# Reworked opening of a GNN layer kernel: first adjacency units loaded in uneven pieces, first-branch products taken from unsplit fp32 data, and the split work of the first units reordered across the engines

A Trainium2 kernel in raw Bass, reviewed for correctness before it was run.

## The reference

~~~python
import numpy as np
import jax
import jax.numpy as jnp
def _softmax(x, axis=-1):
    return jax.nn.softmax(x, axis=axis)
def _gelu(x):
    return jax.nn.gelu(x, approximate=True)
def _silu(x):
    return jax.nn.silu(x)
def _sigmoid(x):
    return jax.nn.sigmoid(x)
def _layernorm(x, axis=-1, eps=1e-05):
    m = jnp.mean(x, axis=axis, keepdims=True)
    v = jnp.var(x, axis=axis, keepdims=True)
    return (x - m) / jnp.sqrt(v + eps)
def _scatter_add(tgt, idx, src, axis=0):
    return tgt.at[idx].add(src)
def _segment_sum(src, seg, n):
    return jax.ops.segment_sum(src, seg, n)
kernel_name = 'mk_adj_preln_d1_adj_r2_e95156'
def setup_inputs(seed: int=0):
    np.random.seed(seed)
    _w = jnp.asarray
    def _rec_inputs():
        import jax
        import jax.numpy as jnp
        _gk = jax.random.key(seed)
        x = -0.0005207 + 1.001 * jax.random.normal(jax.random.fold_in(_gk, 1), (4096, 128), jnp.float32)
        _w = (1.0 + jnp.arange(4096, dtype=jnp.float32)) ** (-0.5)
        _w = _w / _w.mean()
        _pij = jnp.clip(0.000488281 * _w[:, None] * _w[None, :], 0.0, 1.0)
        _a = jax.random.uniform(jax.random.fold_in(_gk, 2), (4096, 4096)) < _pij
        _a = jnp.logical_or(_a, jnp.eye(4096, dtype=bool))
        _af = _a.astype(jnp.float32)
        _af = _af * jax.random.uniform(jax.random.fold_in(_gk, 3), (4096, 4096), jnp.float32, 0.05, 1)
        adj = _af
        return (x, adj)
    x, adj = _rec_inputs()
    def _L0_gnn_setup():
        import jax, jax.numpy as jnp
        import numpy as np
        N = 4096
        D = 128
        L = 3
        def _cxin_conv(x, a, eps, W, b):
            ax = a @ x
            h = ax + (1.0 + eps[0]) * ax
            for i in range(L):
                h = jax.nn.relu(h @ W[i].T + b[i])
            return h
        key = jax.random.key(seed)
        ks = jax.random.split(key, 8)
        s = 1.0 / np.sqrt(D)
        return {'x1': jax.random.normal(ks[0], (N, D), jnp.float32), 'x2': jax.random.normal(ks[1], (N, D), jnp.float32), 'G1': jax.random.uniform(ks[2], (N, N), jnp.float32), 'G2': jax.random.uniform(ks[3], (N, N), jnp.float32), 'eps1': jnp.zeros((1,), jnp.float32), 'eps2': jnp.zeros((1,), jnp.float32), 'W1': jax.random.normal(ks[4], (L, D, D), jnp.float32) * s, 'b1': jnp.zeros((L, D), jnp.float32), 'W2': jax.random.normal(ks[5], (L, D, D), jnp.float32) * s, 'b2': jnp.zeros((L, D), jnp.float32), 'Wm': jax.random.normal(ks[6], (D, 2 * D), jnp.float32) * (1.0 / np.sqrt(2 * D)), 'bm': jnp.zeros((D,), jnp.float32)}
    _L0_gnn_all = _L0_gnn_setup()
    _L0_gnn_in = {k: v for k, v in _L0_gnn_all.items() if k in ('x2', 'eps1', 'eps2', 'W1', 'b1', 'W2', 'b2', 'Wm', 'bm')}
    del _L0_gnn_all
    return {'x': x, 'adj': adj, 'L0_gnn_x2': _L0_gnn_in['x2'], 'L0_gnn_eps1': _L0_gnn_in['eps1'], 'L0_gnn_eps2': _L0_gnn_in['eps2'], 'L0_gnn_W1': _L0_gnn_in['W1'], 'L0_gnn_b1': _L0_gnn_in['b1'], 'L0_gnn_W2': _L0_gnn_in['W2'], 'L0_gnn_b2': _L0_gnn_in['b2'], 'L0_gnn_Wm': _L0_gnn_in['Wm'], 'L0_gnn_bm': _L0_gnn_in['bm']}
def reference(x, adj, L0_gnn_x2, L0_gnn_eps1, L0_gnn_eps2, L0_gnn_W1, L0_gnn_b1, L0_gnn_W2, L0_gnn_b2, L0_gnn_Wm, L0_gnn_bm):
    import jax
    import jax.numpy as jnp
    def _L0_gnn_ref(x1, x2, G1, G2, eps1, eps2, W1, b1, W2, b2, Wm, bm):
        import jax, jax.numpy as jnp
        import numpy as np
        N = 4096
        D = 128
        L = 3
        def _cxin_conv(x, a, eps, W, b):
            ax = a @ x
            h = ax + (1.0 + eps[0]) * ax
            for i in range(L):
                h = jax.nn.relu(h @ W[i].T + b[i])
            return h
        out1 = _cxin_conv(x1, G1, eps1, W1, b1)
        out2 = _cxin_conv(x2, G2, eps2, W2, b2)
        merged = jnp.concatenate((out1, out2), axis=1)
        return merged @ Wm.T + bm
    h = jnp.maximum(_layernorm(x, axis=-1), 0.0)
    x = x + _L0_gnn_ref(h, L0_gnn_x2, adj, adj, L0_gnn_eps1, L0_gnn_eps2, L0_gnn_W1, L0_gnn_b1, L0_gnn_W2, L0_gnn_b2, L0_gnn_Wm, L0_gnn_bm)
    return x
_drawn_inputs = setup_inputs
def setup_inputs(seed=0):
    import zlib
    import numpy as np
    out = dict(_drawn_inputs(seed))
    spreads = {'L0_gnn_b1': (0.0, 0.1), 'L0_gnn_b2': (0.0, 0.1), 'L0_gnn_bm': (0.0, 0.1)}
    factors = {}
    for name, (base, spread) in spreads.items():
        noise = np.random.default_rng([zlib.crc32(name.encode()), seed]).standard_normal(out[name].shape)
        drawn = base * np.exp(spread * noise) if base else spread * noise
        out[name] = jnp.asarray(drawn.astype(out[name].dtype))
    for name, factor in factors.items():
        out[name] = (out[name] * factor).astype(out[name].dtype)
    return out
~~~

## The kernel before

This version passed the check below.

~~~python
from contextlib import ExitStack
import concourse.bass as bass
from concourse import mybir
def gnn_layer_kernel(nc, adj_tiles, adj_first, x_tiles, x2_tiles, x_t, w_t, bias_t, eps, out_t):
    F32 = mybir.dt.float32
    F32R = mybir.dt.float32r
    ALU = mybir.AluOpType
    ACT = mybir.ActivationFunctionType
    UNITS_ALL, P, UNIT_COLS = adj_tiles.shape
    D = x_t.shape[0]
    N = x_t.shape[1]
    CW = 512
    JB = UNIT_COLS // CW
    CHUNKS = N // CW
    U = UNITS_ALL // CHUNKS
    BLOCKS = N // P
    RING = 4
    LAYERS = 3
    STEPS = LAYERS + 1
    MATS = 2 * LAYERS + 2
    LN_EPS = 1e-5
    BRANCH_ORDER = (1, 0)
    FIRST_BRANCH = BRANCH_ORDER[0]
    assert U % RING == 0 and U == 8
    FINE_LOADS = 2
    FINE_SIGNALS = JB - 1
    X_SLOTS = 4
    WARM_UP = 15
    FILLERS = 2
    OPENING = [(u, c) for u in range(U - 2) for c in range(2)]
    OPENING += [(u, c) for c in range(2) for u in (U - 2, U - 1)]
    USED_AFTER = [OPENING.index((U - 1, c)) + 1 for c in range(2)]
    TURN = 2
    LAYER_AFTER = {1: 0, 3: 1, 5: 2}
    MERGE_AFTER = 6
    OPERAND_AFTER = {1: 0, 3: 1, 5: 2, 7: 3}
    TURN_LAYER_AFTER = {0: (0, 2), 2: (1, 0), 3: (1, 1), 4: (1, 2)}
    TURN_MERGE_AFTER = {1: 0, 5: 1}
    TURN_OPERAND_AFTER = {3: (0, 2), 4: (0, 3), 5: (1, 0), 6: (1, 1), 7: (1, 2)}
    LAST = CHUNKS - 1
    LAST_LAYER_AFTER = {0: 0, 1: 1, 2: 2}
    LAST_MERGE_AFTER = 3
    LAST_OPERAND_AFTER = {1: 0, 3: 1, 4: 2, 5: 3}
    SPLIT_FROM = 4
    ACT_QUARTERS, DVE_QUARTERS = (0, 2), (1, 3)
    QUARTERS = 4
    QUARTER = CW // QUARTERS
    with ExitStack() as ctx:
        def sb(name, shape, dt=F32):
            return ctx.enter_context(nc.sbuf_tensor(name, shape, dt))
        def bank(name):
            return ctx.enter_context(nc.psum_tensor(name, [P, CW], F32))
        def sem(name):
            return ctx.enter_context(nc.semaphore(name))
        adj_raw = sb("adj_raw", [P, RING, UNIT_COLS])
        adj_hi = sb("adj_hi", [P, RING, UNIT_COLS], F32R)
        adj_lo = sb("adj_lo", [P, RING, UNIT_COLS], F32R)
        feat_hi = sb("feat_hi", [P, 2, BLOCKS, D], F32R)
        feat_lo = sb("feat_lo", [P, 2, BLOCKS, D], F32R)
        x_rows = sb("x_rows", [P, X_SLOTS, JB, D])
        x2_rows = sb("x2_rows", [P, X_SLOTS, JB, D])
        stats = sb("stats", [P, JB, 6])
        mean_var = sb("mean_var", [P, JB, 2])
        var_eps = sb("var_eps", [P, JB])
        std = sb("std", [P, JB])
        rstd0 = sb("rstd0", [P, JB])
        newton = sb("newton", [P, JB])
        rstd = sb("rstd", [P, JB])
        shift = sb("shift", [P, JB])
        w_raw = sb("w_raw", [P, MATS, D])
        w_hi = sb("w_hi", [P, MATS, D], F32R)
        w_lo = sb("w_lo", [P, MATS, D], F32R)
        bias = sb("bias", [P, MATS - 1])
        eps_sb = sb("eps_sb", [P, 2])
        ax_scale = sb("ax_scale", [P, 2])
        root_of_zero = sb("root_of_zero", [P, 1])
        zeros = sb("zeros", [P, CW], mybir.dt.bfloat16)
        act_f = sb("act_f", [P, 2, CW])
        act_hi = sb("act_hi", [P, 2, CW], F32R)
        act_lo = sb("act_lo", [P, 2, CW], F32R)
        x_res = sb("x_res", [P, CW])
        y_sb = sb("y_sb", [P, CW])
        acc = [bank(f"acc{b}") for b in range(2)]
        hidden = [bank(f"hidden{b}") for b in range(2)]
        merged = bank("merged")
        second_acc = [bank(f"second_acc{b}") for b in range(2)]
        hidden_quarter = [hidden[0], second_acc[0], hidden[1], second_acc[1]]
        merged_pair = [merged, bank("merged_pair")]
        raw_loaded = [sem(f"raw_loaded{s}") for s in range(RING)]
        fine_loaded = [sem(f"fine_loaded{s}") for s in range(FINE_LOADS * FINE_SIGNALS)]
        x_loaded = [sem(f"x_loaded{s}") for s in range(X_SLOTS)]
        x2_loaded = [sem(f"x2_loaded{s}") for s in range(X_SLOTS)]
        w_loaded = sem("w_loaded")
        bias_loaded = sem("bias_loaded")
        eps_loaded = sem("eps_loaded")
        res_loaded = sem("res_loaded")
        out_stored = sem("out_stored")
        hi_made = sem("hi_made")
        lo_made = sem("lo_made")
        fine_hi_made = sem("fine_hi_made")
        fine_lo_made = sem("fine_lo_made")
        zeros_made = sem("zeros_made")
        unit_used = sem("unit_used")
        stats_step = sem("stats_step")
        var_made = sem("var_made")
        std_made = sem("std_made")
        rstd_made = sem("rstd_made")
        feat1_hi_made = sem("feat1_hi_made")
        relu_made = sem("relu_made")
        feat2_hi_made = sem("feat2_hi_made")
        feat1_lo_made = sem("feat1_lo_made")
        feat2_lo_made = sem("feat2_lo_made")
        w_hi_made = sem("w_hi_made")
        w_lo_made = sem("w_lo_made")
        scale_made = sem("scale_made")
        first_acc_done = sem("first_acc_done")
        hidden_done = [sem(f"hidden_done{b}") for b in range(2)]
        act_hi_made = [sem(f"act_hi_made{b}") for b in range(2)]
        act_f_made = [sem(f"act_f_made{b}") for b in range(2)]
        act_lo_made = [sem(f"act_lo_made{b}") for b in range(2)]
        merged_done = sem("merged_done")
        y_made = sem("y_made")
        quarter_f_made = [sem(f"quarter_f_made{q}") for q in range(QUARTERS)]
        quarter_done = [sem(f"quarter_done{q}") for q in range(QUARTERS)]
        pair_y_made = [sem(f"pair_y_made{p}") for p in range(2)]
        pair_stored = [sem(f"pair_stored{p}") for p in range(2)]
        def f32(ap):
            return ap.bitcast(F32)
        def quarter(q):
            return slice(q * QUARTER, (q + 1) * QUARTER)
        def pair(p):
            return slice(2 * p * QUARTER, 2 * (p + 1) * QUARTER)
        first, late = BRANCH_ORDER
        block = ctx.enter_context(nc.Block())
        @block.sync
        def _(sp):
            def load_unit(c, u):
                sp.wait_ge(lo_made, c * U + (u + 1 - RING))
                sp.dma_start(adj_raw[:, u % RING, :], adj_tiles[c * U + u]).then_inc(raw_loaded[u % RING], 16)
            def load_x(u):
                if u >= X_SLOTS:
                    sp.wait_ge(feat1_lo_made, u + 1 - X_SLOTS)
                sp.dma_start(x_rows[:, u % X_SLOTS], x_tiles[u]).then_inc(x_loaded[u % X_SLOTS], 16)
            def load_x2(u):
                if u >= X_SLOTS:
                    sp.wait_ge(feat2_lo_made, u + 1 - X_SLOTS)
                sp.dma_start(x2_rows[:, u % X_SLOTS], x2_tiles[u]).then_inc(x2_loaded[u % X_SLOTS], 16)
            for s, (u, c) in enumerate(OPENING):
                if c == 0:
                    load_x2(u)
                    load_x(u)
                if s < FINE_LOADS:
                    for j in range(JB):
                        cols = slice(j * CW, (j + 1) * CW)
                        done = fine_loaded[s * FINE_SIGNALS + j] if j < FINE_SIGNALS else raw_loaded[s]
                        sp.dma_start(adj_raw[:, s, cols], adj_first[s * JB + j]).then_inc(done, 16)
                else:
                    if s >= RING:
                        sp.wait_ge(lo_made, s + 1 - RING)
                    sp.dma_start(adj_raw[:, s % RING, :], adj_tiles[c * U + u]).then_inc(raw_loaded[s % RING], 16)
                if s == len(OPENING) - 4:
                    sp.dma_start(w_raw[:, :, :], w_t).then_inc(w_loaded, 16)
                    sp.dma_start(bias[:, :], bias_t).then_inc(bias_loaded, 16)
                    sp.dma_start(eps_sb[:, :], eps.partition_broadcast(P)).then_inc(eps_loaded, 16)
            with sp.Fori(TURN, CHUNKS) as c:
                for u in range(U):
                    load_unit(c, u)
            sp.wait_ge(pair_y_made[0], 1)
            sp.dma_start(out_t[:, N - CW:N - 2 * QUARTER], y_sb[:, pair(0)]).then_inc(pair_stored[0], 16)
            sp.wait_ge(pair_stored[0], 16)
            sp.wait_ge(pair_stored[1], 16)
        @block.gpsimd
        def _(pool):
            for u in range(U):
                rows = slice(u * JB, (u + 1) * JB)
                pool.wait_ge(x2_loaded[u % X_SLOTS], 16 * (u // X_SLOTS + 1))
                pool.wait_ge(feat2_hi_made, u + 1)
                nc.gpsimd.tensor_tensor(feat_lo[:, 1, rows, :], x2_rows[:, u % X_SLOTS], f32(feat_hi[:, 1, rows, :]),
                                        ALU.subtract).then_inc(feat2_lo_made, 1)
                pool.wait_ge(feat1_hi_made, u + 1)
                pool.wait_ge(relu_made, u + 1)
                nc.gpsimd.tensor_tensor(feat_lo[:, 0, rows, :], x_rows[:, u % X_SLOTS], f32(feat_hi[:, 0, rows, :]),
                                        ALU.subtract).then_inc(feat1_lo_made, 1)
            pool.dma_start(x_res[:, :], x_t[:, 0:CW]).then_inc(res_loaded, 16)
            with pool.Fori(0, CHUNKS - 1) as c:
                pool.wait_ge(y_made, c + 1)
                pool.dma_start(out_t[:, bass.ds(c * CW, CW)], y_sb[:, :]).then_inc(out_stored, 16)
                pool.wait_ge(out_stored, 16 * (c + 1))
                pool.dma_start(x_res[:, :], x_t[:, bass.ds(c * CW + CW, CW)]).then_inc(res_loaded, 16)
            pool.wait_ge(out_stored, 16 * (CHUNKS - 1))
        @block.scalar
        def _(act):
            def high_of_unit(c, u):
                act.wait_ge(raw_loaded[u % RING], 16 * (c * (U // RING) + (u // RING + 1)))
                act.wait_ge(unit_used, c * U + (u + 1 - RING))
                nc.scalar.activation(adj_hi[:, u % RING, :], adj_raw[:, u % RING, :], ACT.Copy).then_inc(hi_made, 1)
            def source(m, k, b):
                if k > 0:
                    act.wait_ge(hidden_done[b], m * LAYERS + k)
                    return hidden[b], dict(func=ACT.Relu, bias=bias[:, b * LAYERS + k - 1:b * LAYERS + k])
                if b == FIRST_BRANCH:
                    act.wait_ge(first_acc_done, m + 1)
                else:
                    act.wait_ge(unit_used, USED_AFTER[m] if isinstance(m, int) and m < TURN else m * U + U)
                if isinstance(m, int) and m == 1:
                    act.wait_ge(merged_done, 1)
                return (second_acc if isinstance(m, int) and m == 1 else acc)[b], dict(func=ACT.Identity, scale=ax_scale[:, b:b + 1])
            def branch_operand(m, k, b):
                src, how = source(m, k, b)
                nc.scalar.activation(act_hi[:, b, :], src[:, :], **how).then_inc(act_hi_made[b], 1)
                nc.scalar.activation(act_f[:, b, :], src[:, :], **how).then_inc(act_f_made[b], 1)
            def operand(m, k):
                for b in BRANCH_ORDER:
                    branch_operand(m, k, b)
            def fine_high(s, j):
                cols, last = slice(j * CW, (j + 1) * CW), j == FINE_SIGNALS
                act.wait_ge(raw_loaded[s] if last else fine_loaded[s * FINE_SIGNALS + j], 16)
                nc.scalar.activation(adj_hi[:, s, cols], adj_raw[:, s, cols], ACT.Copy).then_inc(
                    hi_made if last else fine_hi_made, 1)
            def high_of_opening(s):
                if s < FINE_LOADS:
                    for j in range(JB):
                        fine_high(s, j)
                    return
                act.wait_ge(raw_loaded[s % RING], 16 * (s // RING + 1))
                if s >= RING:
                    act.wait_ge(unit_used, s + 1 - RING)
                nc.scalar.activation(adj_hi[:, s % RING, :], adj_raw[:, s % RING, :], ACT.Copy).then_inc(hi_made, 1)
            def high_of_x2(u):
                act.wait_ge(x2_loaded[u % X_SLOTS], 16 * (u // X_SLOTS + 1))
                nc.scalar.activation(feat_hi[:, 1, u * JB:(u + 1) * JB, :], x2_rows[:, u % X_SLOTS],
                                     ACT.Copy).then_inc(feat2_hi_made, 1)
            def std_of_x(u):
                act.wait_ge(var_made, u + 1)
                nc.scalar.activation(std[:, :], var_eps[:, :], ACT.Sqrt).then_inc(std_made, 1)
            def rectify(u):
                act.wait_ge(rstd_made, u + 1)
                for j in range(JB):
                    xs = x_rows[:, u % X_SLOTS, j, :]
                    last = nc.scalar.activation(xs, xs, ACT.Relu, bias=shift[:, j:j + 1], scale=rstd[:, j:j + 1])
                last.then_inc(relu_made, 1)
                act.wait_ge(relu_made, u + 1)
                nc.scalar.activation(feat_hi[:, 0, u * JB:(u + 1) * JB, :], x_rows[:, u % X_SLOTS],
                                     ACT.Copy).then_inc(feat1_hi_made, 1)
            act.wait_ge(zeros_made, 1)
            nc.scalar.activation(root_of_zero[:, :], zeros[:, 0:1], ACT.Sqrt)
            for u in range(U - 2):
                high_of_x2(u)
                std_of_x(u)
                high_of_opening(2 * u)
                high_of_opening(2 * u + 1)
                rectify(u)
            for u in (U - 2, U - 1):
                high_of_x2(u)
                std_of_x(u)
                high_of_opening(OPENING.index((u, 0)))
                rectify(u)
            for u in (U - 2, U - 1):
                high_of_opening(OPENING.index((u, 1)))
            act.wait_ge(w_loaded, 16)
            nc.scalar.activation(w_hi[:, :, :], w_raw[:, :, :], ACT.Copy).then_inc(w_hi_made, 1)
            act.wait_ge(bias_loaded, 16)
            act.wait_ge(scale_made, 1)
            branch_operand(0, 0, first)
            high_of_unit(TURN, 0)
            branch_operand(0, 0, late)
            high_of_unit(TURN, 1)
            operand(0, 1)
            for u in range(2, U):
                high_of_unit(TURN, u)
                if u in TURN_OPERAND_AFTER:
                    operand(*TURN_OPERAND_AFTER[u])
            operand(1, STEPS - 1)
            with act.Fori(TURN + 1, LAST) as c:
                for u in range(U):
                    high_of_unit(c, u)
                    if u in OPERAND_AFTER:
                        operand(c - 1, OPERAND_AFTER[u])
            for u in range(U):
                high_of_unit(LAST, u)
                if u in LAST_OPERAND_AFTER:
                    operand(LAST - 1, LAST_OPERAND_AFTER[u])
            for k in range(STEPS):
                branch_operand(LAST, k, first)
            act.wait_ge(unit_used, CHUNKS * U)
            for q in range(QUARTERS):
                nc.scalar.activation(act_f[:, late, quarter(q)], acc[late][:, quarter(q)], ACT.Identity,
                                     scale=ax_scale[:, late:late + 1]).then_inc(quarter_f_made[q], 1)
            for l in range(LAYERS):
                for q in ACT_QUARTERS:
                    act.wait_ge(quarter_done[q], l + 1)
                    nc.scalar.activation(act_f[:, late, quarter(q)], hidden_quarter[q][:, 0:QUARTER], ACT.Relu,
                                         bias=bias[:, late * LAYERS + l:late * LAYERS + l + 1]).then_inc(
                                             quarter_f_made[q], 1)
            act.wait_ge(pair_y_made[1], 1)
            act.dma_start(out_t[:, N - 2 * QUARTER:N], y_sb[:, pair(1)]).then_inc(pair_stored[1], 16)
            act.wait_ge(pair_stored[1], 16)
        @block.vector
        def _(dve):
            chain = [0]
            def step(ins):
                chain[0] += 1
                ins.then_inc(stats_step, 1)
                dve.wait_ge(stats_step, chain[0])
            def low_of_unit(c, u):
                dve.wait_ge(raw_loaded[u % RING], 16 * (c * (U // RING) + (u // RING + 1)))
                dve.wait_ge(hi_made, c * U + (u + 1))
                dve.wait_ge(unit_used, c * U + (u + 1 - RING))
                nc.vector.tensor_tensor(adj_lo[:, u % RING, :], adj_raw[:, u % RING, :], f32(adj_hi[:, u % RING, :]),
                                        ALU.subtract).then_inc(lo_made, 1)
            def low_of_branch(m, k, b):
                dve.wait_ge(act_hi_made[b], m * STEPS + (k + 1))
                dve.wait_ge(act_f_made[b], m * STEPS + (k + 1))
                nc.vector.tensor_tensor(act_lo[:, b, :], act_f[:, b, :], f32(act_hi[:, b, :]),
                                        ALU.subtract).then_inc(act_lo_made[b], 1)
            def low_of_operand(m, k):
                for b in BRANCH_ORDER:
                    low_of_branch(m, k, b)
            def result(m):
                dve.wait_ge(merged_done, m + 1)
                dve.wait_ge(res_loaded, 16 * (m + 1))
                nc.vector.scalar_tensor_tensor(y_sb[:, :], merged[:, :], bias[:, MATS - 2:MATS - 1], x_res[:, :],
                                               ALU.add, ALU.add).then_inc(y_made, 1)
            def variances(u):
                dve.wait_ge(x_loaded[u % X_SLOTS], 16 * (u // X_SLOTS + 1))
                for j in range(JB):
                    last = nc.vector.bn_stats(stats[:, j, :], x_rows[:, u % X_SLOTS, j, :])
                step(last)
                for j in range(JB):
                    last = nc.vector.bn_aggr(mean_var[:, j, :], stats[:, j, :])
                step(last)
                nc.vector.tensor_scalar(var_eps[:, :], mean_var[:, :, 1], LN_EPS, None, ALU.add).then_inc(var_made, 1)
            def scale_and_shift(u):
                r0, nt = rstd0[:, :], newton[:, :]
                dve.wait_ge(std_made, u + 1)
                step(nc.vector.reciprocal(r0, std[:, :]))
                step(nc.vector.tensor_tensor(nt, r0, r0, ALU.mult))
                step(nc.vector.scalar_tensor_tensor(nt, nt, -0.5, var_eps[:, :], ALU.mult, ALU.mult))
                step(nc.vector.scalar_tensor_tensor(rstd[:, :], nt, 1.5, r0, ALU.add, ALU.mult))
                nc.vector.scalar_tensor_tensor(shift[:, :], mean_var[:, :, 0], -1.0, rstd[:, :],
                                               ALU.mult, ALU.mult).then_inc(rstd_made, 1)
            def fine_low(s, j):
                cols, last = slice(j * CW, (j + 1) * CW), j == FINE_SIGNALS
                dve.wait_ge(raw_loaded[s] if last else fine_loaded[s * FINE_SIGNALS + j], 16)
                if last:
                    dve.wait_ge(hi_made, s + 1)
                else:
                    dve.wait_ge(fine_hi_made, s * FINE_SIGNALS + j + 1)
                nc.vector.tensor_tensor(adj_lo[:, s, cols], adj_raw[:, s, cols], f32(adj_hi[:, s, cols]),
                                        ALU.subtract).then_inc(lo_made if last else fine_lo_made, 1)
            def low_of_opening(s):
                if s < FINE_LOADS:
                    for j in range(JB):
                        fine_low(s, j)
                    return
                dve.wait_ge(raw_loaded[s % RING], 16 * (s // RING + 1))
                dve.wait_ge(hi_made, s + 1)
                if s >= RING:
                    dve.wait_ge(unit_used, s + 1 - RING)
                nc.vector.tensor_tensor(adj_lo[:, s % RING, :], adj_raw[:, s % RING, :], f32(adj_hi[:, s % RING, :]),
                                        ALU.subtract).then_inc(lo_made, 1)
            nc.vector.memset(zeros[:, :], 0.0).then_inc(zeros_made, 1)
            for u in range(U - 2):
                variances(u)
                scale_and_shift(u)
                low_of_opening(2 * u)
                low_of_opening(2 * u + 1)
            for u in (U - 2, U - 1):
                variances(u)
                scale_and_shift(u)
                low_of_opening(OPENING.index((u, 0)))
            for u in (U - 2, U - 1):
                low_of_opening(OPENING.index((u, 1)))
            dve.wait_ge(w_hi_made, 1)
            nc.vector.tensor_tensor(w_lo[:, :, :], w_raw[:, :, :], f32(w_hi[:, :, :]),
                                    ALU.subtract).then_inc(w_lo_made, 1)
            dve.wait_ge(eps_loaded, 16)
            dve.wait_ge(bias_loaded, 16)
            nc.vector.tensor_scalar(ax_scale[:, :], eps_sb[:, :], 1.0, 1.0, ALU.add, ALU.add).then_inc(scale_made, 1)
            low_of_branch(0, 0, first)
            low_of_unit(TURN, 0)
            low_of_branch(0, 0, late)
            low_of_unit(TURN, 1)
            low_of_operand(0, 1)
            for u in range(2, U):
                low_of_unit(TURN, u)
                if u in TURN_OPERAND_AFTER:
                    if TURN_OPERAND_AFTER[u] == (1, 0):
                        result(0)
                    low_of_operand(*TURN_OPERAND_AFTER[u])
            low_of_operand(1, STEPS - 1)
            result(1)
            with dve.Fori(TURN + 1, LAST) as c:
                for u in range(U):
                    low_of_unit(c, u)
                    if u in OPERAND_AFTER:
                        low_of_operand(c - 1, OPERAND_AFTER[u])
                result(c - 1)
            for u in range(U):
                low_of_unit(LAST, u)
                if u in LAST_OPERAND_AFTER:
                    low_of_operand(LAST - 1, LAST_OPERAND_AFTER[u])
            result(LAST - 1)
            for k in range(STEPS):
                low_of_branch(LAST, k, first)
            for l in range(LAYERS):
                for q in DVE_QUARTERS:
                    dve.wait_ge(quarter_done[q], l + 1)
                    nc.vector.tensor_scalar(act_f[:, late, quarter(q)], hidden_quarter[q][:, 0:QUARTER],
                                            bias[:, late * LAYERS + l:late * LAYERS + l + 1], 0.0,
                                            ALU.add, ALU.max).then_inc(quarter_f_made[q], 1)
            dve.wait_ge(res_loaded, 16 * CHUNKS)
            for p in range(2):
                for q in (2 * p, 2 * p + 1):
                    dve.wait_ge(quarter_done[q], LAYERS + 1)
                nc.vector.scalar_tensor_tensor(y_sb[:, pair(p)], merged_pair[p][:, 0:2 * QUARTER],
                                               bias[:, MATS - 2:MATS - 1], x_res[:, pair(p)],
                                               ALU.add, ALU.add).then_inc(pair_y_made[p], 1)
        @block.tensor
        def _(pe):
            def product(out, lhs_hi, lhs_lo, rhs_hi, rhs_lo, start, stop, lo_ready):
                nc.tensor.matmul(out, lhs_lo, rhs_hi, start=start, stop=False)
                nc.tensor.matmul(out, lhs_hi, rhs_hi, start=False, stop=False)
                if lo_ready is not None:
                    pe.wait_ge(*lo_ready)
                return nc.tensor.matmul(out, lhs_hi, rhs_lo, start=False, stop=stop)
            def idle_products(n):
                for _ in range(n):
                    nc.tensor.matmul(merged[:, :], zeros[:, 0:P], zeros[:, :], start=True, stop=True)
            def columns(u, j):
                return u % RING, slice(j * CW, (j + 1) * CW)
            def opening_bank(c, b):
                return (second_acc if c else acc)[b]
            def fine_aggregate(s, b):
                u, c = OPENING[s]
                out = opening_bank(c, b)
                pe.wait_ge(feat2_hi_made if b else feat1_hi_made, u + 1)
                for j in range(JB):
                    if j < FINE_SIGNALS:
                        pe.wait_ge(fine_hi_made, s * FINE_SIGNALS + j + 1)
                    else:
                        pe.wait_ge(hi_made, s + 1)
                    slot, cols = columns(s, j)
                    nc.tensor.matmul(out[:, :], feat_hi[:, b, u * JB + j, :], adj_hi[:, slot, cols],
                                     start=(u == 0 and j == 0), stop=False)
                    if s == 0 and b == first:
                        idle_products(FILLERS)
                for j in range(JB):
                    if j < FINE_SIGNALS:
                        pe.wait_ge(fine_lo_made, s * FINE_SIGNALS + j + 1)
                    else:
                        pe.wait_ge(lo_made, s + 1)
                    slot, cols = columns(s, j)
                    nc.tensor.matmul(out[:, :], feat_hi[:, b, u * JB + j, :], adj_lo[:, slot, cols],
                                     start=False, stop=False)
                pe.wait_ge(feat2_lo_made if b else feat1_lo_made, u + 1)
                for j in range(JB):
                    slot, cols = columns(s, j)
                    last = nc.tensor.matmul(out[:, :], feat_lo[:, b, u * JB + j, :], adj_hi[:, slot, cols],
                                            start=False, stop=False)
                signal(u, b, last)
            def opening_aggregate(s, b):
                u, c = OPENING[s]
                out = opening_bank(c, b)
                pe.wait_ge(hi_made, s + 1)
                pe.wait_ge(feat2_hi_made if b else feat1_hi_made, u + 1)
                pe.wait_ge(feat2_lo_made if b else feat1_lo_made, u + 1)
                for j in range(JB):
                    slot, cols = columns(s, j)
                    last = product(out[:, :], feat_hi[:, b, u * JB + j, :], feat_lo[:, b, u * JB + j, :],
                                   adj_hi[:, slot, cols], adj_lo[:, slot, cols],
                                   start=False, stop=(u == U - 1 and j == JB - 1),
                                   lo_ready=(lo_made, s + 1) if j == 0 else None)
                signal(u, b, last)
            def aggregate(c, u, b):
                if u == 0:
                    pe.wait_ge(act_f_made[b], 1 if isinstance(c, int) and c == TURN else (c - 1) * STEPS + 1)
                pe.wait_ge(hi_made, c * U + (u + 1))
                for j in range(JB):
                    s, cols = columns(u, j)
                    last = product(acc[b][:, :], feat_hi[:, b, u * JB + j, :], feat_lo[:, b, u * JB + j, :],
                                   adj_hi[:, s, cols], adj_lo[:, s, cols],
                                   start=(u == 0 and j == 0), stop=(u == U - 1 and j == JB - 1),
                                   lo_ready=(lo_made, c * U + (u + 1)) if j == 0 else None)
                signal(u, b, last)
            def signal(u, b, last):
                if b != FIRST_BRANCH:
                    last.then_inc(unit_used, 1)
                elif u == U - 1:
                    last.then_inc(first_acc_done, 1)
            def branch_layer(m, l, b):
                w = b * LAYERS + l
                pe.wait_ge(act_hi_made[b], m * STEPS + (l + 1))
                pe.wait_ge(act_f_made[b], m * STEPS + (l + 1))
                product(hidden[b][:, :], w_hi[:, w, :], w_lo[:, w, :], act_hi[:, b, :], act_lo[:, b, :],
                        start=True, stop=True,
                        lo_ready=(act_lo_made[b], m * STEPS + (l + 1))).then_inc(hidden_done[b], 1)
            def layer(m, l):
                if isinstance(m, int) and m == 0 and l == 0:
                    pe.wait_ge(w_hi_made, 1)
                    pe.wait_ge(w_lo_made, 1)
                for b in BRANCH_ORDER:
                    branch_layer(m, l, b)
            def merge(m):
                for b in BRANCH_ORDER:
                    w = 2 * LAYERS + b
                    pe.wait_ge(act_hi_made[b], m * STEPS + STEPS)
                    last = product(merged[:, :], w_hi[:, w, :], w_lo[:, w, :], act_hi[:, b, :], act_lo[:, b, :],
                                   start=(b == BRANCH_ORDER[0]), stop=(b == BRANCH_ORDER[1]), lo_ready=(act_lo_made[b], m * STEPS + STEPS))
                last.then_inc(merged_done, 1)
            def last_merge_of_first():
                w, ready = 2 * LAYERS + first, LAST * STEPS + STEPS
                pe.wait_ge(act_hi_made[first], ready)
                for p in range(2):
                    product(merged_pair[p][:, 0:2 * QUARTER], w_hi[:, w, :], w_lo[:, w, :], act_hi[:, first, pair(p)],
                            act_lo[:, first, pair(p)], start=True, stop=False,
                            lo_ready=(act_lo_made[first], ready) if p == 0 else None)
            def quarter_layer(l, q):
                pe.wait_ge(quarter_f_made[q], l + 1)
                nc.tensor.matmul(hidden_quarter[q][:, 0:QUARTER], w_raw[:, late * LAYERS + l, :],
                                 act_f[:, late, quarter(q)], start=True, stop=True).then_inc(quarter_done[q], 1)
            def quarter_merge(q):
                pe.wait_ge(quarter_f_made[q], LAYERS + 1)
                at = (q % 2) * QUARTER
                nc.tensor.matmul(merged_pair[q // 2][:, at:at + QUARTER], w_raw[:, 2 * LAYERS + late, :],
                                 act_f[:, late, quarter(q)], start=False, stop=(q % 2 == 1)).then_inc(quarter_done[q], 1)
            pe.wait_ge(zeros_made, 1)
            idle_products(WARM_UP)
            for s in range(0, len(OPENING), 2):
                for b in BRANCH_ORDER:
                    for at in (s, s + 1):
                        if at < FINE_LOADS:
                            fine_aggregate(at, b)
                        else:
                            opening_aggregate(at, b)
                    if s == len(OPENING) - 2:
                        layer(0, 0 if b == first else 1)
            for u in range(U):
                for b in BRANCH_ORDER:
                    aggregate(TURN, u, b)
                if u in TURN_LAYER_AFTER:
                    layer(*TURN_LAYER_AFTER[u])
                if u in TURN_MERGE_AFTER:
                    merge(TURN_MERGE_AFTER[u])
            with pe.Fori(TURN + 1, LAST) as c:
                for u in range(U):
                    for b in BRANCH_ORDER:
                        aggregate(c, u, b)
                    if u in LAYER_AFTER:
                        layer(c - 1, LAYER_AFTER[u])
                    if u == MERGE_AFTER:
                        merge(c - 1)
            for u in range(SPLIT_FROM):
                for b in BRANCH_ORDER:
                    aggregate(LAST, u, b)
                if u in LAST_LAYER_AFTER:
                    layer(LAST - 1, LAST_LAYER_AFTER[u])
                if u == LAST_MERGE_AFTER:
                    merge(LAST - 1)
            for u in range(SPLIT_FROM, U):
                aggregate(LAST, u, first)
            for u in range(SPLIT_FROM, U):
                aggregate(LAST, u, late)
                if u < U - 1:
                    branch_layer(LAST, u - SPLIT_FROM, first)
            last_merge_of_first()
            for l in range(LAYERS):
                for q in range(QUARTERS):
                    quarter_layer(l, q)
            for q in range(QUARTERS):
                quarter_merge(q)
def kernel(x, adj, L0_gnn_x2, L0_gnn_eps1, L0_gnn_eps2, L0_gnn_W1, L0_gnn_b1, L0_gnn_W2, L0_gnn_b2, L0_gnn_Wm,
           L0_gnn_bm):
    import numpy as np
    import concourse.bacc as bacc
    from concourse import mybir
    from concourse.bass_utils import run_bass_kernel_spmd
    P, CW, JB = 128, 512, 4
    x, adj, x2 = np.asarray(x), np.asarray(adj), np.asarray(L0_gnn_x2)
    n, d = x.shape
    units = n // (P * JB)
    def rows(a):
        return np.ascontiguousarray(a.reshape(units, JB, P, d).transpose(0, 2, 1, 3))
    adj_tiles = adj.reshape(n // CW, CW, units, JB, P).transpose(0, 2, 4, 3, 1)
    adj_units = adj_tiles.reshape(n // CW * units, P, JB, CW)
    first_blocks = adj_units[[0, units]].transpose(0, 2, 1, 3).reshape(2 * JB, P, CW)
    ins = {
        "adj_first": first_blocks,
        "adj_tiles": adj_tiles.reshape(n // CW * units, P, JB * CW),
        "x_tiles": rows(x),
        "x2_tiles": rows(x2),
        "x_t": x.T,
        "w_t": np.concatenate([np.asarray(L0_gnn_W1).transpose(2, 0, 1), np.asarray(L0_gnn_W2).transpose(2, 0, 1),
                               np.asarray(L0_gnn_Wm).reshape(d, 2, d).transpose(2, 1, 0)], axis=1),
        "bias_t": np.concatenate([np.asarray(L0_gnn_b1), np.asarray(L0_gnn_b2),
                                  np.asarray(L0_gnn_bm).reshape(1, d)]).T,
        "eps": np.concatenate([np.asarray(L0_gnn_eps1), np.asarray(L0_gnn_eps2)]),
    }
    ins = {k: np.ascontiguousarray(v) for k, v in ins.items()}
    nc = bacc.Bacc("TRN2", target_bir_lowering=False, num_devices=1)
    aps = {k: nc.dram_tensor(k, v.shape, mybir.dt.from_np(v.dtype), kind="ExternalInput").ap() for k, v in ins.items()}
    out_t = nc.dram_tensor("out_t", (d, n), mybir.dt.float32, kind="ExternalOutput").ap()
    gnn_layer_kernel(nc, out_t=out_t, **aps)
    r = run_bass_kernel_spmd(nc, [ins], core_ids=[0])
    return r.results[0]["out_t"].T
~~~

## The change

The change shortens the start of the kernel. TensorE begins the x2 branch directly from `x2_rows` and `adj_raw` in plain fp32 as each piece of the first two adjacency units lands, without waiting for the hi/lo split. The split of x2 block 0 is then only needed by later chunks, so it moves behind block 1. LayerNorm of x and the adjacency splits are interleaved, and a new semaphore `raw_used` protects the raw slots while TensorE reads them.

~~~diff
--- before.py
+++ after.py
@@ -1,8 +1,8 @@
 from contextlib import ExitStack
 import concourse.bass as bass
 from concourse import mybir
-def gnn_layer_kernel(nc, adj_tiles, adj_first, x_tiles, x2_tiles, x_t, w_t, bias_t, eps, out_t):
+def gnn_layer_kernel(nc, adj_tiles, adj_first, adj_second, x_tiles, x2_tiles, x_t, w_t, bias_t, eps, out_t):
     F32 = mybir.dt.float32
     F32R = mybir.dt.float32r
     ALU = mybir.AluOpType
     ACT = mybir.ActivationFunctionType
@@ -21,13 +21,11 @@
     LN_EPS = 1e-5
     BRANCH_ORDER = (1, 0)
     FIRST_BRANCH = BRANCH_ORDER[0]
     assert U % RING == 0 and U == 8
-    FINE_LOADS = 2
-    FINE_SIGNALS = JB - 1
+    PIECES = ((1, 1, 1, 1), (2, 2))
     X_SLOTS = 4
-    WARM_UP = 15
-    FILLERS = 2
+    WARM_UP = 9
     OPENING = [(u, c) for u in range(U - 2) for c in range(2)]
     OPENING += [(u, c) for c in range(2) for u in (U - 2, U - 1)]
     USED_AFTER = [OPENING.index((U - 1, c)) + 1 for c in range(2)]
     TURN = 2
@@ -86,9 +84,9 @@
         second_acc = [bank(f"second_acc{b}") for b in range(2)]
         hidden_quarter = [hidden[0], second_acc[0], hidden[1], second_acc[1]]
         merged_pair = [merged, bank("merged_pair")]
         raw_loaded = [sem(f"raw_loaded{s}") for s in range(RING)]
-        fine_loaded = [sem(f"fine_loaded{s}") for s in range(FINE_LOADS * FINE_SIGNALS)]
+        fine_loaded = [sem(f"fine_loaded{i}") for i in range(sum(len(p) - 1 for p in PIECES))]
         x_loaded = [sem(f"x_loaded{s}") for s in range(X_SLOTS)]
         x2_loaded = [sem(f"x2_loaded{s}") for s in range(X_SLOTS)]
         w_loaded = sem("w_loaded")
         bias_loaded = sem("bias_loaded")
@@ -100,8 +98,9 @@
         fine_hi_made = sem("fine_hi_made")
         fine_lo_made = sem("fine_lo_made")
         zeros_made = sem("zeros_made")
         unit_used = sem("unit_used")
+        raw_used = sem("raw_used")
         stats_step = sem("stats_step")
         var_made = sem("var_made")
         std_made = sem("std_made")
         rstd_made = sem("rstd_made")
@@ -125,8 +124,18 @@
         pair_y_made = [sem(f"pair_y_made{p}") for p in range(2)]
         pair_stored = [sem(f"pair_stored{p}") for p in range(2)]
         def f32(ap):
             return ap.bitcast(F32)
+        def piece(s, i):
+            at = sum(PIECES[s][:i])
+            return range(at, at + PIECES[s][i]), (None if i == len(PIECES[s]) - 1
+                                                  else sum(len(p) - 1 for p in PIECES[:s]) + i)
+        def piece_load(s, i):
+            js, n = piece(s, i)
+            cols = slice(js.start * CW, js.stop * CW)
+            return adj_raw[:, s, cols], (adj_first, adj_second)[s][i], raw_loaded[s] if n is None else fine_loaded[n]
+        def x2_count(u):
+            return {0: 2, 1: 1}.get(u, u + 1)
         def quarter(q):
             return slice(q * QUARTER, (q + 1) * QUARTER)
         def pair(p):
             return slice(2 * p * QUARTER, 2 * (p + 1) * QUARTER)
@@ -142,23 +151,30 @@
                     sp.wait_ge(feat1_lo_made, u + 1 - X_SLOTS)
                 sp.dma_start(x_rows[:, u % X_SLOTS], x_tiles[u]).then_inc(x_loaded[u % X_SLOTS], 16)
             def load_x2(u):
                 if u >= X_SLOTS:
-                    sp.wait_ge(feat2_lo_made, u + 1 - X_SLOTS)
+                    sp.wait_ge(feat2_lo_made, x2_count(u - X_SLOTS))
                 sp.dma_start(x2_rows[:, u % X_SLOTS], x2_tiles[u]).then_inc(x2_loaded[u % X_SLOTS], 16)
+            load_x2(0)
+            for i in range(len(PIECES[0])):
+                if i == len(PIECES[0]) - 1:
+                    load_x(0)
+                to, piece_of, done = piece_load(0, i)
+                sp.dma_start(to, piece_of).then_inc(done, 16)
+            for i in range(len(PIECES[1])):
+                to, piece_of, done = piece_load(1, i)
+                sp.dma_start(to, piece_of).then_inc(done, 16)
             for s, (u, c) in enumerate(OPENING):
+                if s < len(PIECES):
+                    continue
                 if c == 0:
                     load_x2(u)
                     load_x(u)
-                if s < FINE_LOADS:
-                    for j in range(JB):
-                        cols = slice(j * CW, (j + 1) * CW)
-                        done = fine_loaded[s * FINE_SIGNALS + j] if j < FINE_SIGNALS else raw_loaded[s]
-                        sp.dma_start(adj_raw[:, s, cols], adj_first[s * JB + j]).then_inc(done, 16)
-                else:
-                    if s >= RING:
-                        sp.wait_ge(lo_made, s + 1 - RING)
-                    sp.dma_start(adj_raw[:, s % RING, :], adj_tiles[c * U + u]).then_inc(raw_loaded[s % RING], 16)
+                if s >= RING:
+                    sp.wait_ge(lo_made, s + 1 - RING)
+                    if s < RING + len(PIECES):
+                        sp.wait_ge(raw_used, s + 1 - RING)
+                sp.dma_start(adj_raw[:, s % RING, :], adj_tiles[c * U + u]).then_inc(raw_loaded[s % RING], 16)
                 if s == len(OPENING) - 4:
                     sp.dma_start(w_raw[:, :, :], w_t).then_inc(w_loaded, 16)
                     sp.dma_start(bias[:, :], bias_t).then_inc(bias_loaded, 16)
                     sp.dma_start(eps_sb[:, :], eps.partition_broadcast(P)).then_inc(eps_loaded, 16)
@@ -170,18 +186,26 @@
             sp.wait_ge(pair_stored[0], 16)
             sp.wait_ge(pair_stored[1], 16)
         @block.gpsimd
         def _(pool):
-            for u in range(U):
+            def low_of_x2(u):
                 rows = slice(u * JB, (u + 1) * JB)
                 pool.wait_ge(x2_loaded[u % X_SLOTS], 16 * (u // X_SLOTS + 1))
-                pool.wait_ge(feat2_hi_made, u + 1)
+                pool.wait_ge(feat2_hi_made, x2_count(u))
                 nc.gpsimd.tensor_tensor(feat_lo[:, 1, rows, :], x2_rows[:, u % X_SLOTS], f32(feat_hi[:, 1, rows, :]),
                                         ALU.subtract).then_inc(feat2_lo_made, 1)
+            def low_of_x(u):
+                rows = slice(u * JB, (u + 1) * JB)
                 pool.wait_ge(feat1_hi_made, u + 1)
                 pool.wait_ge(relu_made, u + 1)
                 nc.gpsimd.tensor_tensor(feat_lo[:, 0, rows, :], x_rows[:, u % X_SLOTS], f32(feat_hi[:, 0, rows, :]),
                                         ALU.subtract).then_inc(feat1_lo_made, 1)
+            low_of_x(0)
+            for u in range(1, U):
+                low_of_x2(u)
+                low_of_x(u)
+                if u == 1:
+                    low_of_x2(0)
             pool.dma_start(x_res[:, :], x_t[:, 0:CW]).then_inc(res_loaded, 16)
             with pool.Fori(0, CHUNKS - 1) as c:
                 pool.wait_ge(y_made, c + 1)
                 pool.dma_start(out_t[:, bass.ds(c * CW, CW)], y_sb[:, :]).then_inc(out_stored, 16)
@@ -211,18 +235,15 @@
                 nc.scalar.activation(act_f[:, b, :], src[:, :], **how).then_inc(act_f_made[b], 1)
             def operand(m, k):
                 for b in BRANCH_ORDER:
                     branch_operand(m, k, b)
-            def fine_high(s, j):
-                cols, last = slice(j * CW, (j + 1) * CW), j == FINE_SIGNALS
-                act.wait_ge(raw_loaded[s] if last else fine_loaded[s * FINE_SIGNALS + j], 16)
+            def piece_high(s, i):
+                js, n = piece(s, i)
+                cols = slice(js.start * CW, js.stop * CW)
+                act.wait_ge(raw_loaded[s] if n is None else fine_loaded[n], 16)
                 nc.scalar.activation(adj_hi[:, s, cols], adj_raw[:, s, cols], ACT.Copy).then_inc(
-                    hi_made if last else fine_hi_made, 1)
+                    hi_made if n is None else fine_hi_made, 1)
             def high_of_opening(s):
-                if s < FINE_LOADS:
-                    for j in range(JB):
-                        fine_high(s, j)
-                    return
                 act.wait_ge(raw_loaded[s % RING], 16 * (s // RING + 1))
                 if s >= RING:
                     act.wait_ge(unit_used, s + 1 - RING)
                 nc.scalar.activation(adj_hi[:, s % RING, :], adj_raw[:, s % RING, :], ACT.Copy).then_inc(hi_made, 1)
@@ -243,14 +264,25 @@
                 nc.scalar.activation(feat_hi[:, 0, u * JB:(u + 1) * JB, :], x_rows[:, u % X_SLOTS],
                                      ACT.Copy).then_inc(feat1_hi_made, 1)
             act.wait_ge(zeros_made, 1)
             nc.scalar.activation(root_of_zero[:, :], zeros[:, 0:1], ACT.Sqrt)
-            for u in range(U - 2):
+            for i in range(len(PIECES[0])):
+                piece_high(0, i)
+            std_of_x(0)
+            piece_high(1, 0)
+            rectify(0)
+            piece_high(1, 1)
+            for u in range(1, U - 2):
                 high_of_x2(u)
-                std_of_x(u)
+                if u > 1:
+                    std_of_x(u)
                 high_of_opening(2 * u)
+                if u == 1:
+                    std_of_x(u)
                 high_of_opening(2 * u + 1)
                 rectify(u)
+                if u == 1:
+                    high_of_x2(0)
             for u in (U - 2, U - 1):
                 high_of_x2(u)
                 std_of_x(u)
                 high_of_opening(OPENING.index((u, 0)))
@@ -338,30 +370,40 @@
                 step(nc.vector.scalar_tensor_tensor(nt, nt, -0.5, var_eps[:, :], ALU.mult, ALU.mult))
                 step(nc.vector.scalar_tensor_tensor(rstd[:, :], nt, 1.5, r0, ALU.add, ALU.mult))
                 nc.vector.scalar_tensor_tensor(shift[:, :], mean_var[:, :, 0], -1.0, rstd[:, :],
                                                ALU.mult, ALU.mult).then_inc(rstd_made, 1)
-            def fine_low(s, j):
-                cols, last = slice(j * CW, (j + 1) * CW), j == FINE_SIGNALS
-                dve.wait_ge(raw_loaded[s] if last else fine_loaded[s * FINE_SIGNALS + j], 16)
-                if last:
+            def piece_low(s, i):
+                js, n = piece(s, i)
+                cols = slice(js.start * CW, js.stop * CW)
+                if n is None:
+                    dve.wait_ge(raw_loaded[s], 16)
                     dve.wait_ge(hi_made, s + 1)
                 else:
-                    dve.wait_ge(fine_hi_made, s * FINE_SIGNALS + j + 1)
+                    dve.wait_ge(fine_loaded[n], 16)
+                    dve.wait_ge(fine_hi_made, n + 1)
                 nc.vector.tensor_tensor(adj_lo[:, s, cols], adj_raw[:, s, cols], f32(adj_hi[:, s, cols]),
-                                        ALU.subtract).then_inc(lo_made if last else fine_lo_made, 1)
+                                        ALU.subtract).then_inc(lo_made if n is None else fine_lo_made, 1)
             def low_of_opening(s):
-                if s < FINE_LOADS:
-                    for j in range(JB):
-                        fine_low(s, j)
-                    return
                 dve.wait_ge(raw_loaded[s % RING], 16 * (s // RING + 1))
                 dve.wait_ge(hi_made, s + 1)
                 if s >= RING:
                     dve.wait_ge(unit_used, s + 1 - RING)
                 nc.vector.tensor_tensor(adj_lo[:, s % RING, :], adj_raw[:, s % RING, :], f32(adj_hi[:, s % RING, :]),
                                         ALU.subtract).then_inc(lo_made, 1)
             nc.vector.memset(zeros[:, :], 0.0).then_inc(zeros_made, 1)
-            for u in range(U - 2):
+            for i in range(2):
+                piece_low(0, i)
+            variances(0)
+            scale_and_shift(0)
+            for i in range(2, len(PIECES[0])):
+                piece_low(0, i)
+            for i in range(len(PIECES[1])):
+                piece_low(1, i)
+            variances(1)
+            low_of_opening(2)
+            scale_and_shift(1)
+            low_of_opening(3)
+            for u in range(2, U - 2):
                 variances(u)
                 scale_and_shift(u)
                 low_of_opening(2 * u)
                 low_of_opening(2 * u + 1)
@@ -423,43 +465,59 @@
                 nc.tensor.matmul(out, lhs_hi, rhs_hi, start=False, stop=False)
                 if lo_ready is not None:
                     pe.wait_ge(*lo_ready)
                 return nc.tensor.matmul(out, lhs_hi, rhs_lo, start=False, stop=stop)
-            def idle_products(n):
-                for _ in range(n):
-                    nc.tensor.matmul(merged[:, :], zeros[:, 0:P], zeros[:, :], start=True, stop=True)
             def columns(u, j):
                 return u % RING, slice(j * CW, (j + 1) * CW)
             def opening_bank(c, b):
                 return (second_acc if c else acc)[b]
-            def fine_aggregate(s, b):
+            def passes(out, s, b, passes_of, start=False):
+                u = OPENING[s][0]
+                for k, (feat, adj) in enumerate(passes_of):
+                    for j in range(JB):
+                        slot, cols = columns(s, j)
+                        last = nc.tensor.matmul(out[:, :], feat[:, b, u * JB + j, :], adj[:, slot, cols],
+                                                start=start and k == 0 and j == 0, stop=False)
+                return last
+            def raw_aggregate(s):
+                u, c = OPENING[s]
+                out = opening_bank(c, first)
+                pe.wait_ge(x2_loaded[u], 16)
+                for i in range(len(PIECES[s])):
+                    js, n = piece(s, i)
+                    pe.wait_ge(raw_loaded[s] if n is None else fine_loaded[n], 16)
+                    for j in js:
+                        slot, cols = columns(s, j)
+                        last = nc.tensor.matmul(out[:, :], x2_rows[:, u, j, :], adj_raw[:, slot, cols],
+                                                start=(j == 0), stop=False)
+                last.then_inc(raw_used, 1)
+            def pieces_aggregate(s):
+                u, c = OPENING[s]
+                out = opening_bank(c, late)
+                pe.wait_ge(feat1_hi_made, u + 1)
+                pe.wait_ge(hi_made, s + 1)
+                passes(out, s, late, [(feat_hi, adj_hi)], start=True)
+                pe.wait_ge(lo_made, s + 1)
+                passes(out, s, late, [(feat_hi, adj_lo)])
+                pe.wait_ge(feat1_lo_made, u + 1)
+                signal(u, late, passes(out, s, late, [(feat_lo, adj_hi)]))
+            def passes_aggregate(s, b):
                 u, c = OPENING[s]
                 out = opening_bank(c, b)
-                pe.wait_ge(feat2_hi_made if b else feat1_hi_made, u + 1)
-                for j in range(JB):
-                    if j < FINE_SIGNALS:
-                        pe.wait_ge(fine_hi_made, s * FINE_SIGNALS + j + 1)
-                    else:
-                        pe.wait_ge(hi_made, s + 1)
-                    slot, cols = columns(s, j)
-                    nc.tensor.matmul(out[:, :], feat_hi[:, b, u * JB + j, :], adj_hi[:, slot, cols],
-                                     start=(u == 0 and j == 0), stop=False)
-                    if s == 0 and b == first:
-                        idle_products(FILLERS)
-                for j in range(JB):
-                    if j < FINE_SIGNALS:
-                        pe.wait_ge(fine_lo_made, s * FINE_SIGNALS + j + 1)
-                    else:
-                        pe.wait_ge(lo_made, s + 1)
-                    slot, cols = columns(s, j)
-                    nc.tensor.matmul(out[:, :], feat_hi[:, b, u * JB + j, :], adj_lo[:, slot, cols],
-                                     start=False, stop=False)
-                pe.wait_ge(feat2_lo_made if b else feat1_lo_made, u + 1)
-                for j in range(JB):
-                    slot, cols = columns(s, j)
-                    last = nc.tensor.matmul(out[:, :], feat_lo[:, b, u * JB + j, :], adj_hi[:, slot, cols],
-                                            start=False, stop=False)
-                signal(u, b, last)
+                pe.wait_ge(hi_made, s + 1)
+                if b == first:
+                    pe.wait_ge(feat2_hi_made, x2_count(u))
+                    passes(out, s, b, [(feat_hi, adj_hi)])
+                    pe.wait_ge(feat2_lo_made, x2_count(u))
+                    passes(out, s, b, [(feat_lo, adj_hi)])
+                    pe.wait_ge(lo_made, s + 1)
+                    passes(out, s, b, [(feat_hi, adj_lo)])
+                else:
+                    pe.wait_ge(feat1_hi_made, u + 1)
+                    pe.wait_ge(lo_made, s + 1)
+                    passes(out, s, b, [(feat_hi, adj_hi), (feat_hi, adj_lo)])
+                    pe.wait_ge(feat1_lo_made, u + 1)
+                    signal(u, b, passes(out, s, b, [(feat_lo, adj_hi)]))
             def opening_aggregate(s, b):
                 u, c = OPENING[s]
                 out = opening_bank(c, b)
                 pe.wait_ge(hi_made, s + 1)
@@ -524,16 +582,21 @@
                 at = (q % 2) * QUARTER
                 nc.tensor.matmul(merged_pair[q // 2][:, at:at + QUARTER], w_raw[:, 2 * LAYERS + late, :],
                                  act_f[:, late, quarter(q)], start=False, stop=(q % 2 == 1)).then_inc(quarter_done[q], 1)
             pe.wait_ge(zeros_made, 1)
-            idle_products(WARM_UP)
-            for s in range(0, len(OPENING), 2):
+            for _ in range(WARM_UP):
+                nc.tensor.matmul(merged[:, :], zeros[:, 0:P], zeros[:, :], start=True, stop=True)
+            for at in range(len(PIECES)):
+                raw_aggregate(at)
+            for at in range(len(PIECES)):
+                pieces_aggregate(at)
+            for b in BRANCH_ORDER:
+                for at in (2, 3):
+                    passes_aggregate(at, b)
+            for s in range(4, len(OPENING), 2):
                 for b in BRANCH_ORDER:
                     for at in (s, s + 1):
-                        if at < FINE_LOADS:
-                            fine_aggregate(at, b)
-                        else:
-                            opening_aggregate(at, b)
+                        opening_aggregate(at, b)
                     if s == len(OPENING) - 2:
                         layer(0, 0 if b == first else 1)
             for u in range(U):
                 for b in BRANCH_ORDER:
@@ -582,11 +645,11 @@
     def rows(a):
         return np.ascontiguousarray(a.reshape(units, JB, P, d).transpose(0, 2, 1, 3))
     adj_tiles = adj.reshape(n // CW, CW, units, JB, P).transpose(0, 2, 4, 3, 1)
     adj_units = adj_tiles.reshape(n // CW * units, P, JB, CW)
-    first_blocks = adj_units[[0, units]].transpose(0, 2, 1, 3).reshape(2 * JB, P, CW)
     ins = {
-        "adj_first": first_blocks,
+        "adj_first": adj_units[0].transpose(1, 0, 2),
+        "adj_second": adj_units[units].reshape(P, 2, JB // 2 * CW).transpose(1, 0, 2),
         "adj_tiles": adj_tiles.reshape(n // CW * units, P, JB * CW),
         "x_tiles": rows(x),
         "x2_tiles": rows(x2),
         "x_t": x.T,
~~~

## The check

The check is the build for the chip, then a run in the instruction-level simulator with its race detector on. The run must end, and the outputs must be finite and agree with the reference within bounds. The ways it can end:

A. it passes
B. a data race: two accesses to the same memory (SBUF, PSUM or DRAM) that nothing orders, a PSUM bank conflict among them
C. a semaphore race: a wait that different increments can meet, or an increment or clear that is not ordered with a wait and can change what the wait sees
D. deadlock or hang: instructions wait on each other for ever, whether the build finds the cycle, the simulator stops, or the run times out
E. NaN or inf turns up in an output or on the way
F. wrong values: finite, but they differ from the reference by more than the check allows
G. a read of memory that was never written or still holds another tile's data, or an access out of bounds
H. the build refuses the kernel: no space, an operand or instruction that the hardware rules do not allow, or a check of the builder such as low-precision accumulation
I. the chip stops the program with an error

## The review, before the run

The riskiest part is that TensorE is now a reader of `adj_raw` and `x2_rows`, which previously only ScalarE, VectorE and GpSimd read.

**adj_raw slots 0 and 1.** The reload at s=4 or s=5 waits `lo_made` >= 1 or 2, and also `sp.wait_ge(raw_used, s + 1 - RING)`, which is 1 or 2. `raw_used` rises on the last matmul of each `raw_aggregate`, and matmuls complete in program order. ScalarE's reads are covered because VectorE waits for `hi_made` before it raises `lo_made`. Slots 2 and 3 have no raw TensorE reader.

**x2_rows slot 0.** Its readers are both raw aggregates, `high_of_x2(0)` and `low_of_x2(0)`. `load_x2(4)` waits `feat2_lo_made` >= `x2_count(0)` = 2. It comes at s=8, after SP has already waited for `raw_used` >= 2 at s=5. All readers are ordered before it.

**Swapped x2 order.** ScalarE does blocks 1, 0, 2, 3 and so on, and GpSimd does the same. The counts are 1 for block 1, 2 for block 0 and u+1 after that, which is exactly `x2_count`. `opening_aggregate` still uses u+1, but it now starts at s=4, so u >= 2. When chunk `TURN` first reads block 0 of the split x2, TensorE has already waited for both counters to reach 8.

**Piece semaphores.** `piece` gives n = 0, 1, 2 for unit 0 and n = 3 for the first half of unit 1. That makes four `fine_loaded` semaphores with one DMA each. ScalarE raises `fine_hi_made` in the order 0, 1, 2, 3, and VectorE waits n+1. The last pieces raise `raw_loaded`, `hi_made` and `lo_made` once per unit, so later thresholds are unchanged. `raw_loaded[0]` cannot reach 32 before TensorE's wait for 16 is over, because the reload sits behind `raw_used`. `fine_lo_made` now has no waiter. TensorE waits for the unit's `lo_made`, which follows the earlier pieces in VectorE order.

**adj_hi and adj_lo reuse.** `pieces_aggregate` signals `unit_used` 1 and 2. `passes_aggregate` signals 3 and 4, on the late branch only. Rewrites from s=4 wait `s + 1 - RING`, as before.

**LayerNorm temporaries.** `rstd` and `shift` are rewritten in `scale_and_shift(1)` after `std_made` >= 2. ScalarE raises that in `std_of_x(1)`, after `rectify(0)`. `var_eps` is rewritten only after `std_made` for the previous block. Moving `low_of_opening(2)` between `variances(1)` and `scale_and_shift(1)` touches none of these.

**Deadlock.**
- VectorE stops in `scale_and_shift(0)` for `std_of_x(0)`, which needs only `zeros_made`, loads, four high pieces and `var_made` = 1.
- ScalarE does `high_of_opening(2)` before `std_of_x(1)`, and VectorE does `variances(1)` before `low_of_opening(2)`. Neither order closes a cycle.
- `low_of_opening(3)` needs `hi_made` = 4, which comes after `std_of_x(1)` and before `rectify(1)`.
- GpSimd's `low_of_x2(0)` needs `rectify(1)` and `high_of_x2(0)`. Both precede anything that waits for unit 4.
- SP at s=4 has already issued `load_x2(2)` and `load_x(2)`.

**PSUM.** `raw_aggregate` starts `acc[1]` and `second_acc[1]`. `pieces_aggregate` starts `acc[0]` and `second_acc[0]`. Each bank gets one start, then `start=False`, which by the Trainium skill's "PSUM — Partial Sum Buffer" adds where the written bits are set. Warm-up products touch only `merged`, which a later start overwrites. Mixing fp32 and f32r in one group already occurs in `quarter_merge`. An output of 512 fp32 columns fills one bank exactly.

**Layouts.** `adj_units[0].transpose(1, 0, 2)` gives [4, 128, 512]. `adj_second` gives [2, 128, 1024], taken from index `units`, which is chunk 1, unit 0. Both match `adj_raw[:, s, cols]`. Branch 1 is x2, which is what the raw product uses.

**Numerics.** A plain fp32 product is no worse than the three-pass split.

The least trusted place is the raw read of `x2_rows` slot 0. Its reload carries no TensorE wait of its own and relies on the earlier `raw_used` wait in SP order, which holds.

Chances: A 92%, B 3%, C 1%, D 1%, E 0.5%, F 1%, G 0.5%, H 1%, I 0%.

Forecast: A

## The result

The version passed the check. It also gave the right result on a Trainium2 chip.

## Why

The new hazard is that TensorE now reads `adj_raw` and `x2_rows` directly, while the earlier version's release conditions covered only the split readers. The version holds because each new read got an ordering before the DMA that overwrites its bytes.

**adj_raw slots 0 and 1.** SP reloads slot 0 at s=4 and slot 1 at s=5. `lo_made` covers ScalarE and VectorE, because `piece_low` waits for the high part first. It says nothing about TensorE. That is added by `if s < RING + len(PIECES):` with `sp.wait_ge(raw_used, s + 1 - RING)`, giving thresholds 1 and 2. The increment sits on the last matmul of `raw_aggregate`, after every piece. Without that wait, nothing would order the reload after TensorE's reads. A bound of `s < RING + 1` would leave slot 1 exposed in the same way (not run).

The same wait keeps `raw_loaded[0]` and `raw_loaded[1]` from being raised towards 32 while TensorE may still have to test for 16.

**x2_rows slot 0.** It has four readers: two raw aggregates, `high_of_x2(0)` and `low_of_x2(0)`. The reload is `load_x2(4)` at s=8. SP passed `raw_used` >= 2 at s=5, so the TensorE reads are over. The split reads are covered by `sp.wait_ge(feat2_lo_made, x2_count(u - X_SLOTS))`, which is 2.

The old expression `u + 1 - X_SLOTS` would give 1. Block 1 now raises the counter first, so that value could be reached before block 0 is split, and the DMA would overwrite rows still to be read (not run).

**The swapped order and its counters.** ScalarE and GpSimd both process block 1, then block 0, then block 2 onward. `return {0: 2, 1: 1}.get(u, u + 1)` states exactly that order. It is used by SP, by GpSimd's `low_of_x2` and by `passes_aggregate`. `opening_aggregate` keeps `u + 1`, which is correct because it now starts at s=4, where u is 2. If only one engine had changed its order, the same number would name different blocks on different engines.

**Split x2 block 0.** No opening product reads it any more. Its first reader on TensorE is the `TURN` chunk. By then TensorE has waited in `opening_aggregate` for `feat2_hi_made` and `feat2_lo_made` to reach 8.

**Piece numbering.** `piece` returns 0, 1, 2 for unit 0 and 3 for the first half of unit 1. ScalarE raises `fine_hi_made` in that order, so `dve.wait_ge(fine_hi_made, n + 1)` names the right piece. The last piece of each unit raises `hi_made` and `lo_made` once, so all later thresholds keep their meaning.

**adj_hi and adj_lo.** On TensorE, for units 0 and 1 only the late branch reads them, and `pieces_aggregate` signals `unit_used` after its third pass. For units 2 and 3 the first branch goes ahead in TensorE order, and the late branch signals 3 and 4. ScalarE's and VectorE's rewrites wait on those counts.

**LayerNorm temporaries.** In ScalarE's order `rectify(0)` comes before `std_of_x(1)`. VectorE overwrites `rstd` and `shift` in `scale_and_shift(1)`, after `dve.wait_ge(std_made, u + 1)` with value 2. VectorE has by then also waited in `piece_low(1, 1)` for `hi_made` to reach 2, which ScalarE raises after `rectify(0)`. Moving `std_of_x(1)` ahead of `rectify(0)` would deadlock: it waits for `var_made` to reach 2, and VectorE runs `variances(1)` after that `piece_low(1, 1)`, whose high part lies behind `rectify(0)` (not run).

**Numbers.** In the opening each accumulator has one `start`: in `raw_aggregate` for branch 1, in `pieces_aggregate` for branch 0. One unsplit fp32 matmul per j replaces three split ones. The run shows the result is within bounds. It gives no error figure, no timing, and no result for any of the slips above.

## On a chip

The Trainium skill's "DMA: Bandwidth & Descriptors" says that two DMAs in flight on one semaphore can satisfy a wait before the first has landed; here each piece before a unit's last has its own `fine_loaded` semaphore, and the slot reloads that share `raw_loaded` wait for the slot's readers. The check lists a wait that different increments can meet as a semaphore race, and this run reported none. The reported chip result was right, but a right result shows only the timing that occurred, and the ordering argument rests on the code.

## The review in hindsight

The forecast was right. The deciding step was to list TensorE as a new reader of `adj_raw` and `x2_rows` and then find its release: "The reload at s=4 or s=5 waits `lo_made` >= 1 or 2, and also `sp.wait_ge(raw_used, s + 1 - RING)`". The review then saw that `load_x2(4)` has no TensorE wait of its own and closed this with SP's earlier wait for 2 at s=5. It also checked `x2_count` against the actual order on both ScalarE and GpSimd.

One step was asserted rather than shown: "A plain fp32 product is no worse than the three-pass split." Nothing printed gives the error of either form. Better support was available in the code: the version that passed before already used unsplit `w_raw` and `act_f` in `quarter_layer` and `quarter_merge`. The run confirms the bounds, not that comparison.

## What to carry to other kernels

When an engine becomes a new direct reader of a staging buffer, list every DMA that refills that buffer and find, for each, a wait that covers the new reader; that wait may stand earlier in the issuing engine's own order. When blocks are processed in a new order, the counter value for a block changes, so check every wait on that counter in every engine, slot releases included. When loads are cut into pieces, number the pieces in the order in which the producing engine signals them and keep one increment per unit on the old semaphore, raised by the unit's last piece, so that later thresholds keep their counts. For loads, check that a reader waits for each piece's own DMA, because the last DMA's completion does not always show that the earlier ones have landed.
